# Last level of the block-triangular inversion shared between the Vector engine and GpSimd, with reused buffers for the products

A Trainium2 kernel in raw Bass, reviewed for correctness before it was run.

## The reference

~~~python
import numpy as np
import jax
import jax.numpy as jnp
def _softmax(x, axis=-1):
    return jax.nn.softmax(x, axis=axis)
def _gelu(x):
    return jax.nn.gelu(x, approximate=True)
def _silu(x):
    return jax.nn.silu(x)
def _sigmoid(x):
    return jax.nn.sigmoid(x)
def _layernorm(x, axis=-1, eps=1e-05):
    m = jnp.mean(x, axis=axis, keepdims=True)
    v = jnp.var(x, axis=axis, keepdims=True)
    return (x - m) / jnp.sqrt(v + eps)
def _scatter_add(tgt, idx, src, axis=0):
    return tgt.at[idx].add(src)
def _segment_sum(src, seg, n):
    return jax.ops.segment_sum(src, seg, n)
kernel_name = 'mk_seq_postln_d1_jaxref_r8_88e634'
def setup_inputs(seed: int=0):
    np.random.seed(seed)
    _w = jnp.asarray
    def _L0_attn_setup():
        import jax, jax.numpy as jnp
        import numpy as np
        B, T, D = (4, 256, 256)
        H = 8
        DK = D // H
        DV = D // H
        KCONV = 4
        L2_EPS = 1e-06
        RMS_EPS = 1e-05
        def short_conv_silu(x, w):
            t = x.shape[1]
            xp = jnp.pad(x, ((0, 0), (KCONV - 1, 0), (0, 0)))
            y = sum((xp[:, i:i + t, :] * w[:, i] for i in range(KCONV)))
            return jax.nn.silu(y)
        def l2norm(x):
            return x * jax.lax.rsqrt(jnp.sum(x * x, axis=-1, keepdims=True) + L2_EPS)
        def delta_rule(q, k, v, beta):
            q = q * q.shape[-1] ** (-0.5)
            qt = jnp.swapaxes(q, 0, 1)
            kt = jnp.swapaxes(k, 0, 1)
            vt = jnp.swapaxes(v, 0, 1)
            bt = jnp.swapaxes(beta, 0, 1)
            def step(S, inp):
                q_, k_, v_, b_ = inp
                u = b_[..., None] * (v_ - jnp.einsum('bhk,bhkv->bhv', k_, S))
                S = S + jnp.einsum('bhk,bhv->bhkv', k_, u)
                o = jnp.einsum('bhk,bhkv->bhv', q_, S)
                return (S, o)
            S0 = jnp.zeros((q.shape[0], q.shape[2], q.shape[3], v.shape[3]), q.dtype)
            _, o = jax.lax.scan(step, S0, (qt, kt, vt, bt))
            return jnp.swapaxes(o, 0, 1)
        key = jax.random.key(seed)
        ks = jax.random.split(key, 10)
        w = 0.02
        return {'hidden_states': jax.random.normal(ks[0], (B, T, D), jnp.float32), 'Wq': jax.random.normal(ks[1], (D, D), jnp.float32) * w, 'Wk': jax.random.normal(ks[2], (D, D), jnp.float32) * w, 'Wv': jax.random.normal(ks[3], (D, D), jnp.float32) * w, 'Wb': jax.random.normal(ks[4], (D, H), jnp.float32) * w, 'conv_q': jax.random.normal(ks[5], (D, KCONV), jnp.float32) * 0.3, 'conv_k': jax.random.normal(ks[6], (D, KCONV), jnp.float32) * 0.3, 'conv_v': jax.random.normal(ks[7], (D, KCONV), jnp.float32) * 0.3, 'norm_w': jnp.ones((DV,), jnp.float32), 'Wo': jax.random.normal(ks[8], (D, D), jnp.float32) * w}
    _L0_attn_in = _L0_attn_setup()
    def _L0_ffn_setup():
        import jax, jax.numpy as jnp
        import numpy as np
        H = 256
        I = 176
        E = 8
        K = 2
        B, S = (2, 256)
        key = jax.random.key(seed)
        k0, k1, k2, k3, k4 = jax.random.split(key, 5)
        scale = 1.0 / np.sqrt(H)
        x = jax.random.normal(k0, (B, S, H), dtype=jnp.float32)
        Wr = jax.random.normal(k1, (H, E), dtype=jnp.float32) * scale
        Wg = jax.random.normal(k2, (E, H, I), dtype=jnp.float32) * scale
        Wu = jax.random.normal(k3, (E, H, I), dtype=jnp.float32) * scale
        Wd = jax.random.normal(k4, (E, I, H), dtype=jnp.float32) * (1.0 / np.sqrt(I))
        return {'x': x, 'Wr': Wr, 'Wg': Wg, 'Wu': Wu, 'Wd': Wd}
    _L0_ffn_in = _L0_ffn_setup()
    _d = {'L0_attn_hidden_states': _L0_attn_in['hidden_states'], 'L0_attn_Wq': _L0_attn_in['Wq'], 'L0_attn_Wk': _L0_attn_in['Wk'], 'L0_attn_Wv': _L0_attn_in['Wv'], 'L0_attn_Wb': _L0_attn_in['Wb'], 'L0_attn_conv_q': _L0_attn_in['conv_q'], 'L0_attn_conv_k': _L0_attn_in['conv_k'], 'L0_attn_conv_v': _L0_attn_in['conv_v'], 'L0_attn_norm_w': _L0_attn_in['norm_w'], 'L0_attn_Wo': _L0_attn_in['Wo'], 'L0_ffn_Wr': _L0_ffn_in['Wr'], 'L0_ffn_Wg': _L0_ffn_in['Wg'], 'L0_ffn_Wu': _L0_ffn_in['Wu'], 'L0_ffn_Wd': _L0_ffn_in['Wd']}
    _x0 = _d['L0_attn_hidden_states']
    _d['L0_attn_hidden_states'] = jax.random.normal(jax.random.fold_in(jax.random.key(seed), 1), (4, 512, 256), dtype=_x0.dtype)
    del _x0
    return _d
def reference(L0_attn_hidden_states, L0_attn_Wq, L0_attn_Wk, L0_attn_Wv, L0_attn_Wb, L0_attn_conv_q, L0_attn_conv_k, L0_attn_conv_v, L0_attn_norm_w, L0_attn_Wo, L0_ffn_Wr, L0_ffn_Wg, L0_ffn_Wu, L0_ffn_Wd):
    def _L0_attn_ref(hidden_states, Wq, Wk, Wv, Wb, conv_q, conv_k, conv_v, norm_w, Wo):
        import jax, jax.numpy as jnp
        import numpy as np
        B, T, D = (4, 256, 256)
        H = 8
        DK = D // H
        DV = D // H
        KCONV = 4
        L2_EPS = 1e-06
        RMS_EPS = 1e-05
        def short_conv_silu(x, w):
            t = x.shape[1]
            xp = jnp.pad(x, ((0, 0), (KCONV - 1, 0), (0, 0)))
            y = sum((xp[:, i:i + t, :] * w[:, i] for i in range(KCONV)))
            return jax.nn.silu(y)
        def l2norm(x):
            return x * jax.lax.rsqrt(jnp.sum(x * x, axis=-1, keepdims=True) + L2_EPS)
        def delta_rule(q, k, v, beta):
            q = q * q.shape[-1] ** (-0.5)
            qt = jnp.swapaxes(q, 0, 1)
            kt = jnp.swapaxes(k, 0, 1)
            vt = jnp.swapaxes(v, 0, 1)
            bt = jnp.swapaxes(beta, 0, 1)
            def step(S, inp):
                q_, k_, v_, b_ = inp
                u = b_[..., None] * (v_ - jnp.einsum('bhk,bhkv->bhv', k_, S))
                S = S + jnp.einsum('bhk,bhv->bhkv', k_, u)
                o = jnp.einsum('bhk,bhkv->bhv', q_, S)
                return (S, o)
            S0 = jnp.zeros((q.shape[0], q.shape[2], q.shape[3], v.shape[3]), q.dtype)
            _, o = jax.lax.scan(step, S0, (qt, kt, vt, bt))
            return jnp.swapaxes(o, 0, 1)
        x = hidden_states
        q = short_conv_silu(x @ Wq, conv_q)
        k = short_conv_silu(x @ Wk, conv_k)
        v = short_conv_silu(x @ Wv, conv_v)
        b, t = (x.shape[0], x.shape[1])
        q = q.reshape(b, t, H, DK)
        k = k.reshape(b, t, H, DK)
        v = v.reshape(b, t, H, DV)
        q = l2norm(q)
        k = l2norm(k)
        beta = jax.nn.sigmoid(x @ Wb)
        o = delta_rule(q, k, v, beta)
        o = o * jax.lax.rsqrt(jnp.mean(o * o, axis=-1, keepdims=True) + RMS_EPS) * norm_w
        o = o.reshape(b, t, H * DV)
        return o @ Wo
    def _L0_ffn_ref(x, Wr, Wg, Wu, Wd):
        import jax, jax.numpy as jnp
        import numpy as np
        H = 256
        I = 176
        E = 8
        K = 2
        B, S = (2, 256)
        router_logits = jnp.einsum('bsh,he->bse', x, Wr)
        probs = jax.nn.softmax(router_logits.astype(jnp.float32), axis=-1)
        topk_w, topk_idx = jax.lax.top_k(probs, K)
        topk_w = topk_w / jnp.sum(topk_w, axis=-1, keepdims=True)
        onehot = jax.nn.one_hot(topk_idx, E, dtype=topk_w.dtype)
        combine = jnp.einsum('bsk,bske->bse', topk_w, onehot)
        g = jnp.einsum('bsh,ehi->besi', x, Wg)
        u = jnp.einsum('bsh,ehi->besi', x, Wu)
        h = jax.nn.silu(g) * u
        y = jnp.einsum('besi,eih->besh', h, Wd)
        out = jnp.einsum('bse,besh->bsh', combine.astype(x.dtype), y)
        return out
    x = L0_attn_hidden_states
    x = _layernorm(x + _L0_attn_ref(x, L0_attn_Wq, L0_attn_Wk, L0_attn_Wv, L0_attn_Wb, L0_attn_conv_q, L0_attn_conv_k, L0_attn_conv_v, L0_attn_norm_w, L0_attn_Wo), axis=-1)
    x = _layernorm(x + _L0_ffn_ref(x, L0_ffn_Wr, L0_ffn_Wg, L0_ffn_Wu, L0_ffn_Wd), axis=-1)
    return x
_drawn_inputs = setup_inputs
def setup_inputs(seed=0):
    import zlib
    import numpy as np
    out = dict(_drawn_inputs(seed))
    spreads = {'L0_attn_norm_w': (1.0, 0.2)}
    factors = {}
    for name, (base, spread) in spreads.items():
        noise = np.random.default_rng([zlib.crc32(name.encode()), seed]).standard_normal(out[name].shape)
        drawn = base * np.exp(spread * noise) if base else spread * noise
        out[name] = jnp.asarray(drawn.astype(out[name].dtype))
    for name, factor in factors.items():
        out[name] = (out[name] * factor).astype(out[name].dtype)
    return out
~~~

## The kernel before

This version passed the check below.

Parts that the change does not touch are left out, as marked.

~~~python
from contextlib import ExitStack
import concourse.bass as bass
from concourse import mybir
F32 = mybir.dt.float32
F32R = mybir.dt.float32r
F16 = mybir.dt.float16
I32 = mybir.dt.int32
ALU = mybir.AluOpType
ACT = mybir.ActivationFunctionType
AX = mybir.AxisListType
P = 128
B, T, D = 4, 512, 256
H, DH, TAPS = 8, 32, 4
HG, HL = 2, 4
C = 32
NC = T // C
G = HG * NC
KT = D // P
TT = T // P
E, I, TOP = 8, 176, 2
F = E * I
FT = F // P
BANK = 512
L2_EPS, RMS_EPS, LN_EPS = 1e-6, 1e-5, 1e-5
V_FLOOR = 1e-6
MAGIC = float(0x5F3759DF)
HT_CHUNKS = [(0, 4), (4, 8), (8, FT)]
NHT = len(HT_CHUNKS)
STEPS = TT * E + 4
DVE_PREPARE, DVE_MIX, DVE_EXPERTS = 14, 153, 25
def wide(ap):
    return ap.bitcast(F32)
def blocks(ap):
    return ap.rearrange("p (g i) -> p g i", i=C)
def along(ap, n):
    return ap.unsqueeze(2).broadcast_to((ap.shape[0], ap.shape[1], n))
def build(nc, x, wq, wk, wv, wb, cq, ck, cv, norm_w, wo, wr, wg, wu, wd, out):
    ctx = ExitStack()
    FIRST, LAST = 0, B - 1
    def sb(name, shape, dt=F32):
        return ctx.enter_context(nc.sbuf_tensor(name, shape, dt))
    def sem(name):
        return ctx.enter_context(nc.semaphore(name))
    with ctx:
        w_hi, w_lo = (sb(f"w_{s}", [P, KT, 3, D], F32R) for s in ("hi", "lo"))
        wb_hi, wb_lo = (sb(f"wb_{s}", [P, KT, P], F32R) for s in ("hi", "lo"))
        wo_hi, wo_lo = (sb(f"wo_{s}", [P, HG, D], F32R) for s in ("hi", "lo"))
        wr_hi, wr_lo = (sb(f"wr_{s}", [P, KT, E], F32R) for s in ("hi", "lo"))
        gu_hi, gu_lo = (sb(f"gu_{s}", [P, KT, E, 2 * I], F32R) for s in ("hi", "lo"))
        wd_hi, wd_lo = (sb(f"wd_{s}", [P, FT, D], F32R) for s in ("hi", "lo"))
        taps = sb("taps", [P, 3, HG, TAPS])
        norm_col = sb("norm_col", [P, 1])
# ... lines 53 to 55 left out
        before = sb("before", [P, E, E])
        xT_hi, xT_lo = (sb(f"xT_{s}", [P, KT, T], F32R) for s in ("hi", "lo"))
        y = sb("y", [P, 3, HG * T])
        tok = sb("tok", [P, 3, G * C])
        big = sb("big", [P, 2 * G * C])
        bd1, bd2 = (sb(f"bd{j}", [P, 2, G, HL, C], F16) for j in (1, 2))
        halves = [sb(f"halves{j}", [P, 2, G * C], F16) for j in range(2)]
        R_h = sb("R_h", [P, 2, G, 2 * C], F16)
        zb = sb("zb", [P, G * C])
        R = sb("R", [P, G, 2 * C])
        A = sb("A", [P, C * C])
        X = sb("X", [P, C * C])
# ... lines 68 to 73 left out
        stats, mv = sb("stats", [P, TT, 6]), sb("mv", [P, TT, 2])
        x2T_hi, x2T_lo = (sb(f"x2T_{s}", [P, KT, T], F32R) for s in ("hi", "lo"))
        cw = sb("cw", [P, TT, E])
        sg = sb("sg", [P, 2, I])
        h = sb("h", [P, F])
        hT_hi, hT_lo = (sb(f"hT_{s}", [P, 2, 4, P], F32R) for s in ("hi", "lo"))
        stats2, mv2 = sb("stats2", [P, TT, 6]), sb("mv2", [P, TT, 2])
        va2, rs2, rt2 = sb("va2", [P, TT]), sb("rs2", [P, TT]), sb("rt2", [P, TT])
        ri2 = sb("ri2", [P, TT], I32)
        xin = y[:, 0, :].rearrange("p (t n) -> p t n", t=TT)
        sq = y[:].rearrange("p j n -> p (j n)")
        btr = y[:, 2, 0:T]
        xres = y[:, 2, :].rearrange("p (t n) -> p t n", t=TT)
        v_scale = rs[:, 2 * G:2 * G + HG]
        so, ro, to, io = (a[:, 2 * G + HG:] for a in (ss, rs, rt, ri))
        kn, TTr, Mx, QeT = (tok[:, 0, :] for _ in range(4))
        qn, Qe = (tok[:, 1, :] for _ in range(2))
        knf, pt = (tok[:, 2, :] for _ in range(2))
        Mt, otok, of = (zb[:] for _ in range(3))
        Y = zb[:, 0:256]
        scratch = y[:, 1, :]
        pair, tie = (scratch[:, j * TT * E * E:(j + 1) * TT * E * E].rearrange("p (t e f) -> p t e f", t=TT, e=E) for j in range(2))
        rhs1 = big[:].rearrange("p (g n) -> p g n", n=2 * C)
        prod = big[:]
        wr_raw, wb_raw = (zb[:, j * KT * E:(j + 1) * KT * E].rearrange("p (k e) -> p k e", e=E) for j in range(2))
        S_new = zb[:, 0:HG * C].rearrange("p (r n) -> p r n", r=HG)
        lg, pr, rank = (scratch[:, 2 * TT * E * E + j * TT * E:2 * TT * E * E + (j + 1) * TT * E].rearrange("p (t e) -> p t e", e=E) for j in range(3))
        row = scratch[:, 2 * TT * E * E + 3 * TT * E:2 * TT * E * E + 3 * TT * E + 4 * TT].rearrange("p (j t) -> p j t", t=TT)
        Nst, PU = (big[:, j * G * C:(j + 1) * G * C].rearrange("p (g n) -> p g n", n=C) for j in range(2))
        on, sqo = big[:, 0:G * C], big[:, G * C:2 * G * C]
        x1 = xres
        WU_h = R[:].rearrange("p g n -> p (g n)").bitcast(F16).rearrange("p (s g n) -> p s g n", s=2, n=2 * C)
        rhs_h = [a.bitcast(F16).rearrange("p (g n) -> p g n", n=2 * C) for a in (A[:], zb[:])]
        S_h = A[:].bitcast(F16).rearrange("p (s r c n) -> p s r c n", s=2, r=HG, c=NC)
        of_hi, of_lo = (w[:].rearrange("p k t -> p (k t)") for w in (xT_hi, xT_lo))
        yout = x2
        wb_wide = A[:, 0:KT * P].rearrange("p (k n) -> p k n", k=KT)
        def pieces():
            for e in range(E):
                yield gu_hi[:, :, e, :], gu_lo[:, :, e, :], (wg[e], wu[e]), KT
            for f in range(0, FT, 2):
                n = min(2, FT - f)
                yield wd_hi[:, f:f + n, :], wd_lo[:, f:f + n, :], wd.rearrange("e i n -> (e i) n")[f * P:(f + n) * P, :], n
        PIECES = list(pieces())
        slots = [h[:, k * KT * 2 * I:(k + 1) * KT * 2 * I] for k in range(2)]
        def slot(j):
            hi = PIECES[j][0]
            n = hi.shape[1] * hi.shape[2]
            return slots[j % 2][:, 0:n].rearrange("p (t n) -> p t n", t=hi.shape[1])
        def loaded(j):
            return 16 * sum(2 if i < E else 1 for i in range(j % 2, j + 1, 2))
        BETWEEN = [range(0, 2), range(2, 6), range(6, 10), range(10, 14)]
        def earlier(b, k):
            return not isinstance(b, int) or b >= k
        TRANSPOSE_AT = {4: (0, 0), 7: (0, 1), 1: (1, 2)}
        EARLY = 2
        DOWN_AT = {5: (0, 0), 0: (1, 1), 2: (1, 2)}
        def due(table, n):
            t, e = divmod(n, E)
            if e in table and 0 <= t - table[e][0] < TT:
                return t - table[e][0], table[e][1]
            return None
        pa = ctx.enter_context(nc.psum_tensor("pa", [P, 4, BANK], F32))
        pg = [ctx.enter_context(nc.psum_tensor(f"pg{i}", [P, BANK], F32)) for i in range(2)]
        ph = ctx.enter_context(nc.psum_tensor("ph", [P, BANK], F32))
        py = ctx.enter_context(nc.psum_tensor("py", [P, BANK], F32))
        paf = pa[:].rearrange("p r n -> p (r n)")
        pa64 = paf.rearrange("p (g n) -> p g n", n=2 * C)
        names = """ld_x ld_res ld_small ld_w ld_slot0 ld_slot1 st_out
            const_ok split_ok stage_free zero_ok
            xT_ready xT_hi_done xT_lo_done proj_ready tap_done proj_free th_done silu_done tok_done
            sq_done rs_done norm_done bdKt_done knf_done rhs1_done bdK_done mm1_done pt_done A_done
            rhs_hi rhs_lo R_hi R_lo wl_done
            K_hi K_lo bdK_low Kt_hi Kt_lo bdKt_low T_hi T_lo bdT_low P_hi P_lo bdP_low
            M_hi M_lo bdM_low Q_hi Q_lo bdQe_low
            bdP_done inv_done mul_done TT_done bdT_done mm2_done wu_done mm4_done m_done n_done
            mm3_done qe_done pu_done mt_done bdM_done qet_done bdQe_done s_done rec_done o_ready
            otok_done sqo_done ro_done on_done of_done of_hi_done of_lo_done wo_ready x1_done pm_done down_done x2_done
            x2T_ready x2T_hi_done x2T_lo_done lg_ready lm_done exp_done cw_done
            gu_ready silu2_done h_done hT_ready hT_hi_done hT_lo_done y1_done out_ok
            roots_done dve_0 dve_p dve_a dve_m pool_a""".split()
        s = {n: sem(n) for n in names}
        PROJECT_AT = {1: 0, 2: 1, 3: 2, 4: 3, 5: 4, 6: 5, 8: 6}
        BETA_AT = 2
        CONVOLVE_AT = {3 + n: (2 * n, 2 * n + 1) for n in range(9)}
        EXPERT_AT = {c: 22 + c - 8 for c in range(8, NC - 1)}
        SHARE = 2
        TAIL = 29
        def bank_of(n):
            return 1 + (n + 2) % 3
        def steps(step, first, last):
            if step:
                for n in range(first, last):
                    step(n)
        block = ctx.enter_context(nc.Block())
        stage_loads = E + 1
        @block.sync
        def _(sp):
            def load_x(b):
                if b is not FIRST:
                    sp.wait_ge(s["rs_done"], b)
                sp.dma_start(xin[:], x[bass.ds(b, 1), :, :].rearrange("o (t p) n -> p (o t) n", p=P)).then_inc(s["ld_x"], 16)
            def load_res(b):
                if b is not LAST:
                    sp.wait_ge(s["sq_done"], 3 * (b + 2))
                else:
                    sp.wait_ge(s["x2_done"], b)
                sp.dma_start(xres[:], x[bass.ds(b, 1), :, :].rearrange("o (t p) n -> p (o t) n", p=P)).then_inc(s["ld_res"], 16)
            def store(b):
                sp.wait_ge(s["out_ok"], (b + 1))
                sp.dma_start(out[bass.ds(b, 1), :, :].rearrange("o (t p) n -> p (o t) n", p=P), yout[:]).then_inc(s["st_out"], 16)
            load_x(0)
            stage = big[:, 0:3 * KT * D].rearrange("p (t w n) -> p t w n", t=KT, w=3)
            for j, w in enumerate((wk, wq, wv)):
                sp.dma_start(stage[:, :, j, :], w.rearrange("(t p) n -> p t n", p=P)).then_inc(s["ld_w"], 16)
            sp.dma_start(wb_raw[:], wb.rearrange("(t p) n -> p t n", p=P)).then_inc(s["ld_small"], 16)
            for j, w in enumerate((ck, cq, cv)):
                sp.dma_start(taps[:, j, :, :], w.rearrange("(g p) n -> p g n", p=P)).then_inc(s["ld_small"], 16)
            for q in range(HL):
                sp.dma_start(norm_col[q * C:q * C + C, :], norm_w.rearrange("(p o) -> p o", o=1)).then_inc(s["ld_small"], 16)
            sp.dma_start(wr_raw[:], wr.rearrange("(t p) n -> p t n", p=P)).then_inc(s["ld_small"], 16)
            stage_o = big[:, 1536:1536 + HG * D].rearrange("p (g n) -> p g n", g=HG)
            sp.dma_start(stage_o, wo.rearrange("(g p) n -> p g n", p=P)).then_inc(s["ld_w"], 16)
            for j, (hi, lo, src, n) in enumerate(PIECES):
                if j >= 2:
                    sp.wait_ge(s["stage_free"], j - 1)
                if j < E:
                    for half, w in enumerate(src):
                        sp.dma_start(slot(j)[:, :, half * I:(half + 1) * I], w.rearrange("(t p) n -> p t n", p=P)).then_inc(s[f"ld_slot{j % 2}"], 16)
                else:
                    sp.dma_start(slot(j), src.rearrange("(t p) n -> p t n", p=P)).then_inc(s[f"ld_slot{j % 2}"], 16)
                if j == 1:
                    load_x(1)
            load_res(0)
            load_x(2)
            with sp.Fori(1, B - 2) as b:
                load_res(b)
                load_x(b + 2)
# ... lines 212 to 215 left out
            store(B - 1)
            sp.wait_ge(s["st_out"], 16 * B)
        @block.tensor
        def _(pe):
            def three(dst, a_hi, a_lo, b_hi, b_lo, first, last):
                pe.matmul(dst, a_hi, b_hi, start=first, stop=False)
                pe.matmul(dst, a_hi, b_lo, start=False, stop=False)
                return pe.matmul(dst, a_lo, b_hi, start=False, stop=last)
            def three16(dst, bd, g, high, low):
                b_hi, b_lo = (bd[:, part, g, :, :].rearrange("p h i -> p (h i)") for part in range(2))
                pe.matmul(dst, b_hi, high, start=True, stop=False)
                pe.matmul(dst, b_hi, low, start=False, stop=False)
                return pe.matmul(dst, b_lo, high, start=False, stop=True)
            def x_transposes(b):
                pe.wait_ge(s["ld_x"], 16 * (b + 1))
# ... lines 231 to 319 left out
            def router(b):
                pe.wait_ge(s["x2_done"], b + 1)
                for k in range(KT):
                    for t in range(TT):
# ... lines 324 to 385 left out
        def _(act):
# ... lines 387 to 391 left out
            def high(b, src, k, done):
                act.activation(halves[k][:, 0, :], src, ACT.Copy).then_inc(done, 1)
                act.wait_ge(done, b + 1)
            def x_split(b):
# ... lines 396 to 439 left out
            def take_solved(b, step, prepares):
                act.wait_ge(s["TT_done"], b + 1)
                high(b, TTr, 0, s["T_hi"])
                spread(bd1, halves[0], s["bdT_done"], SHARE)
# ... lines 444 to 553 left out
        def _(pool):
            def scale_v(b):
                pool.wait_ge(s["rs_done"], b + 1)
                pool.tensor_tensor(R[:, :, C:2 * C], blocks(tok[:, 2, :]), along(v_beta[:], C), ALU.mult).then_inc(s["norm_done"], 1)
            def normalise(b):
                k_rs, q_rs = rs[:, 0:G], rs[:, G:2 * G]
                pool.tensor_tensor(blocks(kn), blocks(tok[:, 0, :]), along(k_rs, C), ALU.mult).then_inc(s["norm_done"], 1)
                pool.wait_ge(s["norm_done"], 4 * b + 2)
                pool.tensor_tensor(R[:, :, 0:C], blocks(kn), along(nbeta[:], C), ALU.mult).then_inc(s["norm_done"], 1)
                pool.tensor_tensor(blocks(qn), blocks(tok[:, 1, :]), along(q_rs, C), ALU.mult).then_inc(s["norm_done"], 1)
            def low(b, src, k, before, done):
                pool.wait_ge(before, b + 1)
                pool.tensor_tensor(halves[k][:, 1, :], src, halves[k][:, 0, :], ALU.subtract).then_inc(done, 1)
            def low_starts(b):
                low(b, knf, 0, s["K_hi"], s["K_lo"])
                pool.wait_ge(s["rhs_hi"], b + 1)
                pool.tensor_tensor(rhs_h[1], rhs1, rhs_h[0], ALU.subtract).then_inc(s["rhs_lo"], 1)
                low(b, kn, 1, s["Kt_hi"], s["Kt_lo"])
                pool.wait_ge(s["R_hi"], b + 1)
                pool.tensor_tensor(R_h[:, 1, :, :], R[:], R_h[:, 0, :, :], ALU.subtract).then_inc(s["R_lo"], 1)
            def mask_p(b):
                pool.wait_ge(s["pt_done"], b + 1)
                pool.tensor_tensor(blocks(pt), blocks(pt), causal[:].unsqueeze(1).broadcast_to((P, G, C)), ALU.mult).then_inc(s["pm_done"], 1)
                low(b, pt, 1, s["P_hi"], s["P_lo"])
            def low_later(b):
                low(b, Mt, 0, s["M_hi"], s["M_lo"])
                low(b, QeT, 1, s["Q_hi"], s["Q_lo"])
            def normalise_o(b):
                pool.wait_ge(s["roots_done"], b + 2)
                pool.tensor_tensor(blocks(on), blocks(otok), along(ro, C), ALU.mult).then_inc(s["on_done"], 1)
            def low_of(b):
                pool.wait_ge(s["of_hi_done"], b + 1)
                pool.tensor_tensor(of_lo, of, wide(of_hi), ALU.subtract).then_inc(s["of_lo_done"], 1)
            own = [0]
            def settled(ins):
                own[0] += 1
                ins.then_inc(s["pool_a"], 1)
                pool.wait_ge(s["pool_a"], own[0])
            settled(pool.memset(ident[:], 0.0))
            settled(pool.affine_select(out=ident[:], in_=ident[:], compare_op=ALU.not_equal, fill=1.0, base=0, pattern=[[-1, P]], channel_multiplier=1))
            settled(pool.memset(causal[:], 1.0))
            for q in range(HL):
                rows = slice(q * C, q * C + C)
                settled(pool.affine_select(out=causal[rows], in_=causal[rows], compare_op=ALU.is_ge, fill=0.0, base=0, pattern=[[1, C]], channel_multiplier=-1))
            settled(pool.memset(before[:], 1.0))
            pool.affine_select(out=before[:], in_=before[:], compare_op=ALU.is_gt, fill=0.0, base=0, pattern=[[1, E], [-1, E]], channel_multiplier=0).then_inc(s["const_ok"], 1)
            def low_parts(part):
                for j in BETWEEN[part]:
                    pool.wait_ge(s["mul_done"], j + 1)
                    pool.tensor_tensor(PIECES[j][1], slot(j), wide(PIECES[j][0]), ALU.subtract).then_inc(s["stage_free"], 1)
            def body(b, prepares, first=False):
                mask_p(b)
                if first:
                    low_parts(1)
                    low_parts(2)
                low_later(b)
                normalise_o(b)
                if prepares:
                    scale_v(b + 1)
                low_of(b)
                if prepares:
                    normalise(b + 1)
                if first:
                    low_parts(3)
                if prepares:
                    low_starts(b + 1)
            scale_v(0)
            normalise(0)
            low_starts(0)
            low_parts(0)
            body(0, True, True)
            with pool.Fori(1, B - 1) as b:
                body(b, True)
            body(B - 1, False)
        @block.vector
        def _(dve):
            class Own:
                def __init__(self, semaphore, per_batch):
                    self.sem, self.per, self.n, self.b = semaphore, per_batch, 0, 0
                def begin(self, b, n=0):
                    self.b, self.n = b, n
                def __call__(self, ins):
                    self.n += 1
                    ins.then_inc(self.sem, 1)
                    return self.n
                def wait(self, k=None):
                    dve.wait_ge(self.sem, self.per * self.b + (self.n if k is None else k))
            own_p, own, own_m = Own(s["dve_p"], DVE_PREPARE), Own(s["dve_a"], DVE_MIX), Own(s["dve_m"], DVE_EXPERTS)
            def rsqrt(o, a, i, t, r, done=None):
                o(dve.tensor_scalar(i, a.bitcast(I32), 1, None, ALU.logical_shift_right))
                o.wait()
                o(dve.tensor_scalar(i, i, -1.0, MAGIC, ALU.mult, ALU.add))
                guess = i.bitcast(F32)
                for step in range(3):
                    o.wait()
                    o(dve.scalar_tensor_tensor(t, guess, -0.5, guess, ALU.mult, ALU.mult))
                    o.wait()
                    o(dve.tensor_tensor(t, t, a, ALU.mult))
                    o.wait()
                    ins = dve.scalar_tensor_tensor(r, t, 1.5, guess, ALU.add, ALU.mult)
                    if step == 2 and done:
                        ins.then_inc(done, 1)
                        return
                    o(ins)
                    guess = r
                o.wait()
            def moments(o, st, m, var):
                o(dve.tensor_tensor(m[:, :, 0], st[:, :, 1], st[:, :, 4], ALU.add))
                o(dve.tensor_tensor(m[:, :, 1], st[:, :, 1], st[:, :, 4], ALU.subtract))
                o(dve.tensor_tensor(var, st[:, :, 2], st[:, :, 5], ALU.add))
                o.wait()
                o(dve.tensor_scalar(var, var, 1.0 / D, LN_EPS, ALU.mult, ALU.add))
                o(dve.scalar_tensor_tensor(m[:, :, 1], m[:, :, 1], 0.25, m[:, :, 1], ALU.mult, ALU.mult))
                o(dve.tensor_scalar(m[:, :, 0], m[:, :, 0], 0.5, None, ALU.mult))
                o.wait()
                o(dve.tensor_tensor(var, var, m[:, :, 1], ALU.add))
                o.wait()
            def spread_low(b, dst, k, before, done):
                dve.wait_ge(before, b + 1)
                spread_blocks(dst, k, 1, 0, done)
            def spread_blocks(dst, k, part, first, done=None):
                for q in range(first, HL):
                    rows = slice(q * C, q * C + C)
                    last = dve.tensor_copy(dst[rows, part, :, q, :], blocks(halves[k][rows, part, :]))
                if done:
                    last.then_inc(done, 1)
# ... lines 680 to 687 left out
            def convolve(b, part):
                n, tap = divmod(part, TAPS - 1)
                (j, hg), shift = divmod(n, HG), tap + 1
                if tap == 0:
                    dve.wait_ge(s["tap_done"], 6 * b + n + 1)
                else:
                    own_p.wait()
                at = y[:, j, hg * T + shift:(hg + 1) * T]
                ins = dve.scalar_tensor_tensor(at, pa[:, bank_of(n + 1), 0:T - shift], taps[:, j, hg, TAPS - 1 - shift:TAPS - shift], at, ALU.mult, ALU.add)
                if shift == TAPS - 1:
                    ins.then_inc(s["proj_free"], 1)
                else:
                    own_p(ins)
                if n == 2 * HG - 1 and shift == TAPS - 1:
                    dve.wait_ge(s["th_done"], b + 1)
                    own_p(dve.tensor_scalar(beta[:], th[:], 0.5, 0.5, ALU.mult, ALU.add))
                    own_p(dve.tensor_scalar(nbeta[:], th[:], -0.5, -0.5, ALU.mult, ALU.add))
            def sum_squares(o, b):
                for j in range(2):
                    dve.wait_ge(s["sq_done"], 3 * b + j + 1)
                    o(dve.tensor_reduce(ss[:, j * G:(j + 1) * G], blocks(sq[:, j * 1024:(j + 1) * 1024]), AX.X, ALU.add))
                dve.wait_ge(s["sq_done"], 3 * b + 3)
                pairs = v_sum[:].unsqueeze(1).broadcast_to((P, C // HG, HG))
                o(dve.transpose(v_row[:], pairs))
                o.wait()
                o(dve.tensor_reduce(v_all[:], v_row[:], AX.X, ALU.add))
                o.wait()
                o(dve.transpose(v_row[:], v_all[:].broadcast_to((P, C))))
                o(dve.tensor_scalar(ss[:, 0:2 * G], ss[:, 0:2 * G], L2_EPS, None, ALU.add))
                o.wait()
                o(dve.tensor_scalar(ss[:, 2 * G:2 * G + HG], v_row[:, 0:HG], 1.0 / (T * DH), V_FLOOR, ALU.mult, ALU.add))
            def scales(b):
                dve.wait_ge(s["roots_done"], b + 1)
                dve.tensor_tensor(v_beta[:].rearrange("p (r c) -> p r c", r=HG), beta[:].rearrange("p (r c) -> p r c", r=HG), along(v_scale, NC), ALU.mult)
                dve.tensor_scalar(rs[:, G:2 * G], rs[:, G:2 * G], float(DH) ** -0.5, None, ALU.mult).then_inc(s["rs_done"], 1)
            def to_tokens(b, j):
                dve.wait_ge(s["silu_done"], 3 * b + j + 1)
                dve.transpose(tok[:, j, :], y[:, j, :]).then_inc(s["tok_done"], 1)
            def k_to_channels(b):
                dve.wait_ge(s["norm_done"], 4 * b + 2)
                dve.transpose(knf, kn).then_inc(s["knf_done"], 1)
            def to_channels(b):
                dve.wait_ge(s["norm_done"], 4 * b + 3)
                dve.transpose(rhs1[:, :, 0:C], R[:, :, 0:C]).then_inc(s["rhs1_done"], 1)
                dve.wait_ge(s["norm_done"], 4 * (b + 1))
                dve.transpose(rhs1[:, :, C:2 * C], blocks(qn)).then_inc(s["rhs1_done"], 1)
            A3, X3 = (m[:].rearrange("p (i j) -> p i j", j=C) for m in (A, X))
            def cube(at, rows, size):
                return prod[:, at:at + rows * size * size].rearrange("p (i c j) -> p i c j", c=size, j=size)
            def Y3(k, size):
                return Y[:, k * size * size:(k + 1) * size * size].rearrange("p (i j) -> p i j", j=size)
            def take_a(b):
                dve.wait_ge(s["mm1_done"], b + 1)
                dve.transpose(A[:].rearrange("p (i j) -> p i j", j=C), pa64[:, :, 0:C].rearrange("p g i -> p i g")).then_inc(s["A_done"], 1)
            def invert(b, step):
                own.begin(b)
                dve.wait_ge(s["A_done"], b + 1)
                own(dve.tensor_copy(X[:, C::2 * C + 2], A[:, C::2 * C + 2]))
                size = 2
                while size < C:
                    pairs = C // (2 * size)
                    rows = min(size, 8)
                    each = rows * size * size
                    for half in range(2):
                        for r0 in range(0, size, rows):
                            step(size)
                            own.wait()
                            for k in range(pairs):
                                lo, hi = 2 * k * size, (2 * k + 1) * size
                                at = slice(hi + r0, hi + r0 + rows)
                                if half == 0:
                                    left, right = A3[:, at, lo:hi], X3[:, lo:hi, lo:hi]
                                else:
                                    left, right = X3[:, at, hi:hi + size], Y3(k, size)
                                k4 = (P, rows, size, size)
                                own(dve.tensor_tensor(cube(k * each, rows, size), left.unsqueeze(2).broadcast_to(k4), right.rearrange("p j c -> p c j").unsqueeze(1).broadcast_to(k4), ALU.mult))
                            step(size)
                            own.wait()
                            for k in range(pairs):
                                lo, hi = 2 * k * size, (2 * k + 1) * size
                                o3 = Y3(k, size)[:, r0:r0 + rows, :] if half == 0 else X3[:, hi + r0:hi + r0 + rows, lo:hi]
                                own(dve.tensor_reduce(o3, cube(k * each, rows, size), AX.X, ALU.add))
                    size *= 2
                own.wait()
                dve.wait_ge(s["R_lo"], b + 1)
                dve.transpose(blocks(TTr).rearrange("p g i -> p i g"), X3[:]).then_inc(s["TT_done"], 1)
            def take_m(b, step):
                dve.wait_ge(s["T_hi"], b + 1)
                dve.tensor_tensor(halves[0][:, 1, :], TTr, halves[0][:, 0, :], ALU.subtract).then_inc(s["T_lo"], 1)
                spread_blocks(bd1, 0, 0, SHARE)
                spread_low(b, bd1, 0, s["T_lo"], s["bdT_low"])
                steps(step, 18, 20)
                for r in range(4):
                    dve.wait_ge(s["wu_done"], 4 * b + r + 1)
                    gs = slice(8 * r, 8 * r + 8)
                    dve.tensor_tensor(WU_h[:, 1, gs, :], pa64[:, gs, :], WU_h[:, 0, gs, :], ALU.subtract).then_inc(s["wl_done"], 1)
                for r in range(4):
                    dve.wait_ge(s["mm4_done"], 4 * b + r + 1)
                    gs = slice(8 * r, 8 * r + 8)
                    dve.tensor_tensor(blocks(Mx)[:, gs, :], pa64[:, gs, 0:C], eye[:].unsqueeze(1).broadcast_to((P, 8, C)), ALU.add).then_inc(s["m_done"], 1)
                spread_blocks(bd2, 1, 0, SHARE)
                spread_low(b, bd2, 1, s["P_lo"], s["bdP_low"])
                dve.wait_ge(s["m_done"], 4 * (b + 1))
                dve.transpose(Mt, Mx).then_inc(s["mt_done"], 1)
            def recurrence(b, step, prepares):
                for r in range(4):
                    dve.wait_ge(s["mm3_done"], 4 * b + r + 1)
                    gs = slice(8 * r, 8 * r + 8)
                    dve.tensor_tensor(blocks(Qe)[:, gs, :], pa64[:, gs, 0:C], blocks(qn)[:, gs, :], ALU.add).then_inc(s["qe_done"], 1)
                dve.wait_ge(s["qe_done"], 4 * (b + 1))
                dve.transpose(QeT, Qe).then_inc(s["qet_done"], 1)
# ... lines 799 to 806 left out
                for c in range(NC - 1):
                    if c == 0:
                        own(dve.tensor_copy(S_new[:], N4[:, :, 0, :]))
                        own(dve.tensor_copy(S_h[:, 0, :, 1, :], N4[:, :, 0, :]))
                    else:
                        dve.wait_ge(s["rec_done"], (NC - 2) * b + c)
                        at = (c % 2) * HG * C
                        product = pa[:, 0, at:at + HG * C].rearrange("p (r n) -> p r n", r=HG)
                        own(dve.tensor_tensor(S_h[:, 0, :, c + 1, :], product, N4[:, :, c, :], ALU.add))
                        own(dve.tensor_tensor(S_new[:], product, N4[:, :, c, :], ALU.add))
                    own.wait()
                    dve.tensor_tensor(S_h[:, 1, :, c + 1, :], S_new[:], S_h[:, 0, :, c + 1, :], ALU.subtract).then_inc(s["s_done"], 1)
# ... lines 819 to 827 left out
            def take_output(b):
                for hg in range(HG):
                    dve.wait_ge(s["o_ready"], HG * b + hg + 1)
                    dve.wait_ge(s["pu_done"], 4 * (b + 1))
                    gs = slice(hg * NC, (hg + 1) * NC)
                    dve.tensor_tensor(blocks(otok)[:, gs, :], pa[:, 2 + hg, :].rearrange("p (c n) -> p c n", n=C), PU[:, gs, :], ALU.add).then_inc(s["otok_done"], 1)
            def roots(b):
                own(dve.scalar_tensor_tensor(o_eps[:], v_scale, RMS_EPS, v_scale, ALU.mult, ALU.mult))
# ... lines 836 to 845 left out
            def layer_norm(b):
                dve.wait_ge(s["ld_res"], 16 * (b + 1))
                for t in range(TT):
                    dve.wait_ge(s["wo_ready"], TT * b + t + 1)
                    ins = dve.tensor_tensor(x1[:, t, :], pa[:, t, 0:D], xres[:, t, :], ALU.add)
                    if t == TT - 1:
                        ins.then_inc(s["x1_done"], 1)
                    else:
                        first = own(ins)
# ... lines 855 to 864 left out
                for t in range(TT):
                    ins = dve.tensor_scalar(x2[:, t, :], x1[:, t, :], mv[:, t, 0:1], ro[:, t:t + 1], ALU.subtract, ALU.mult)
                ins.then_inc(s["x2_done"], 1)
            def x2_low(b):
                for k in range(KT):
                    dve.wait_ge(s["x2T_hi_done"], KT * b + k + 1)
                    dve.tensor_tensor(x2T_lo[:, k, :], pa[:, k, :], wide(x2T_hi[:, k, :]), ALU.subtract).then_inc(s["x2T_lo_done"], 1)
            def route(b):
# ... lines 873 to 876 left out
                own.wait()
                dve.tensor_tensor(lg[:], logits, row[:, 0, :].unsqueeze(2).broadcast_to(k3), ALU.subtract).then_inc(s["lm_done"], 1)
                dve.wait_ge(s["exp_done"], b + 1)
                own(dve.tensor_reduce(row[:, 1, :], pr[:], AX.X, ALU.add))
# ... lines 881 to 900 left out
                own.wait()
                dve.tensor_tensor(cw[:], rank[:], row[:, 2, :].unsqueeze(2).broadcast_to(k3), ALU.mult).then_inc(s["cw_done"], 1)
                assert b is LAST or own.n == DVE_MIX, own.n
            def experts(m, n):
# ... lines 905 to 908 left out
                if t < TT:
                    if t:
                        dve.wait_ge(s["hT_ready"], NHT * (TT * m + t - 1) + min(((e + 1) * I - 1) // (4 * P) + 1, NHT))
                    dve.wait_ge(s["silu2_done"], TT * E * m + n + 1)
                    dve.scalar_tensor_tensor(h[:, e * I:(e + 1) * I], pg[e % 2][:, I:2 * I], cw[:, t, e:e + 1], sg[:, e % 2, :], ALU.mult, ALU.mult).then_inc(s["h_done"], 1)
                if due(TRANSPOSE_AT, n):
                    t, j = due(TRANSPOSE_AT, n)
# ... lines 916 to 919 left out
                if n % E == 3 and n > E:
                    t = n // E - 1
                    dve.wait_ge(s["down_done"], NHT * (TT * m + t + 1))
                    dve.tensor_tensor(yout[:, t, :], py[:, 0:D], x2[:, t, :], ALU.add).then_inc(s["y1_done"], 1)
                    dve.wait_ge(s["y1_done"], TT * m + t + 1)
                    own_m(dve.bn_stats(stats2[:, t, :], yout[:, t, :]))
                if n == STEPS - 1:
# ... lines 927 to 929 left out
                    for u in range(TT):
                        ins = dve.tensor_scalar(yout[:, u, :], yout[:, u, :], mv2[:, u, 0:1], rs2[:, u:u + 1], ALU.subtract, ALU.mult)
                        if u < TT - 1:
                            own_m(ins)
                    ins.then_inc(s["out_ok"], 1)
                    assert own_m.n == DVE_EXPERTS, own_m.n
            dve.memset(bd1[:], 0.0)
# ... lines 937 to 952 left out
            dve.tensor_copy(wr_hi[:], wr_raw[:])
            dve.tensor_scalar(stage_o, stage_o, norm_col[:], None, ALU.mult).then_inc(k0, 1)
            dve.wait_ge(k0, 2)
            dve.tensor_copy(wo_hi[:], stage_o)
# ... lines 957 to 963 left out
            def body(b, prepares, step):
                place = iter(range(EARLY, 18))
                stage = iter(range(20))
                def within_inversion(size):
                    if size == 2 and next(stage) % 3:
                        return
# ... lines 970 to 1032 left out
NAMES = ["hidden_states", "Wq", "Wk", "Wv", "Wb", "conv_q", "conv_k", "conv_v", "norm_w", "Wo"]
_INS = [f"L0_attn_{n}" for n in NAMES] + [f"L0_ffn_{n}" for n in ("Wr", "Wg", "Wu", "Wd")]
def kernel(**inputs):
# ... lines 1036 to 1040 left out
    for name in _INS:
        a = np.ascontiguousarray(inputs[name])
        arrays[f"in_{name}"] = a
        args.append(nc.dram_tensor(f"in_{name}", a.shape, mybir.dt.from_np(a.dtype), kind="ExternalInput").ap())
    args.append(nc.dram_tensor("out_x", (B, T, D), F32, kind="ExternalOutput").ap())
# ... lines 1046 to 1048 left out
~~~

## The change

The change takes the last doubling step of the 32 by 32 triangular inversion (blocks of 16) and splits its multiplications between VectorE and GpSimd, which would otherwise idle there. It skips the quarter products that are known to be zero because the diagonal blocks are lower triangular. GpSimd's products go into the idle `y[:, 1:3, :]` and into half of `big`, and one VectorE product goes into the idle `halves[0]`. Four new semaphores hand the pieces over, and the last batch's residual load waits until the inversion is done with `y`.

~~~diff
--- before.py
+++ after.py
@@ -93,9 +93,9 @@
         Y = zb[:, 0:256]
         scratch = y[:, 1, :]
         pair, tie = (scratch[:, j * TT * E * E:(j + 1) * TT * E * E].rearrange("p (t e f) -> p t e f", t=TT, e=E) for j in range(2))
         rhs1 = big[:].rearrange("p (g n) -> p g n", n=2 * C)
-        prod = big[:]
+        prod = big[:, :]
         wr_raw, wb_raw = (zb[:, j * KT * E:(j + 1) * KT * E].rearrange("p (k e) -> p k e", e=E) for j in range(2))
         S_new = zb[:, 0:HG * C].rearrange("p (r n) -> p r n", r=HG)
         lg, pr, rank = (scratch[:, 2 * TT * E * E + j * TT * E:2 * TT * E * E + (j + 1) * TT * E].rearrange("p (t e) -> p t e", e=E) for j in range(3))
         row = scratch[:, 2 * TT * E * E + 3 * TT * E:2 * TT * E * E + 3 * TT * E + 4 * TT].rearrange("p (j t) -> p j t", t=TT)
@@ -150,16 +150,34 @@
             mm3_done qe_done pu_done mt_done bdM_done qet_done bdQe_done s_done rec_done o_ready
             otok_done sqo_done ro_done on_done of_done of_hi_done of_lo_done wo_ready x1_done pm_done down_done x2_done
             x2T_ready x2T_hi_done x2T_lo_done lg_ready lm_done exp_done cw_done
             gu_ready silu2_done h_done hT_ready hT_hi_done hT_lo_done y1_done out_ok
-            roots_done dve_0 dve_p dve_a dve_m pool_a""".split()
+            roots_done quarter_done y_top_done pool_y_done pool_x_done dve_0 dve_p dve_a dve_m pool_a""".split()
         s = {n: sem(n) for n in names}
         PROJECT_AT = {1: 0, 2: 1, 3: 2, 4: 3, 5: 4, 6: 5, 8: 6}
         BETA_AT = 2
         CONVOLVE_AT = {3 + n: (2 * n, 2 * n + 1) for n in range(9)}
         EXPERT_AT = {c: 22 + c - 8 for c in range(8, NC - 1)}
         SHARE = 2
         TAIL = 29
+        A3, X3 = (m[:].rearrange("p (i j) -> p i j", j=C) for m in (A, X))
+        pool_prod = y[:, 1:3, :].rearrange("p j n -> p (j n)")
+        x_top_prod = halves[0][:].rearrange("p s n -> p (s n)").bitcast(F32)
+        S, Q = C // 2, C // 4
+        def Y3(k, size):
+            return Y[:, k * size * size:(k + 1) * size * size].rearrange("p (i j) -> p i j", j=size)
+        def cube(buffer, at, rows, columns, depth):
+            return buffer[:, at:at + rows * columns * depth].rearrange("p (i c j) -> p i c j", c=columns, j=depth)
+        def multiply(eng, out4, left, right):
+            k4 = out4.shape
+            return eng.tensor_tensor(out4, left.unsqueeze(2).broadcast_to(k4), right.rearrange("p j c -> p c j").unsqueeze(1).broadcast_to(k4), ALU.mult)
+        def y_cubes(buffer):
+            return cube(buffer, 0, Q, Q, S), cube(buffer, Q * Q * S, Q, Q, Q)
+        def y_products(eng, buffer, r0):
+            left, right = y_cubes(buffer)
+            rows = slice(S + r0, S + r0 + Q)
+            return (multiply(eng, left, A3[:, rows, 0:S], X3[:, 0:S, 0:Q]),
+                    multiply(eng, right, A3[:, rows, Q:S], X3[:, Q:S, Q:S]))
         def bank_of(n):
             return 1 + (n + 2) % 3
         def steps(step, first, last):
             if step:
@@ -176,9 +194,9 @@
             def load_res(b):
                 if b is not LAST:
                     sp.wait_ge(s["sq_done"], 3 * (b + 2))
                 else:
-                    sp.wait_ge(s["x2_done"], b)
+                    sp.wait_ge(s["TT_done"], b + 1)
                 sp.dma_start(xres[:], x[bass.ds(b, 1), :, :].rearrange("o (t p) n -> p (o t) n", p=P)).then_inc(s["ld_res"], 16)
             def store(b):
                 sp.wait_ge(s["out_ok"], (b + 1))
                 sp.dma_start(out[bass.ds(b, 1), :, :].rearrange("o (t p) n -> p (o t) n", p=P), yout[:]).then_inc(s["st_out"], 16)
@@ -574,8 +592,14 @@
             def mask_p(b):
                 pool.wait_ge(s["pt_done"], b + 1)
                 pool.tensor_tensor(blocks(pt), blocks(pt), causal[:].unsqueeze(1).broadcast_to((P, G, C)), ALU.mult).then_inc(s["pm_done"], 1)
                 low(b, pt, 1, s["P_hi"], s["P_lo"])
+            def invert(b):
+                pool.wait_ge(s["quarter_done"], b + 1)
+                y_products(pool, pool_prod, Q)[-1].then_inc(s["pool_y_done"], 1)
+                pool.wait_ge(s["y_top_done"], b + 1)
+                x_low = cube(prod, 0, Q, S, S)
+                multiply(pool, x_low[:, :, :, 0:Q], X3[:, S + Q:C, S:S + Q], Y3(0, S)[:, 0:Q, :]).then_inc(s["pool_x_done"], 1)
             def low_later(b):
                 low(b, Mt, 0, s["M_hi"], s["M_lo"])
                 low(b, QeT, 1, s["Q_hi"], s["Q_lo"])
             def normalise_o(b):
@@ -604,8 +628,10 @@
             def body(b, prepares, first=False):
                 mask_p(b)
                 if first:
                     low_parts(1)
+                invert(b)
+                if first:
                     low_parts(2)
                 low_later(b)
                 normalise_o(b)
                 if prepares:
@@ -730,45 +756,70 @@
                 dve.wait_ge(s["norm_done"], 4 * b + 3)
                 dve.transpose(rhs1[:, :, 0:C], R[:, :, 0:C]).then_inc(s["rhs1_done"], 1)
                 dve.wait_ge(s["norm_done"], 4 * (b + 1))
                 dve.transpose(rhs1[:, :, C:2 * C], blocks(qn)).then_inc(s["rhs1_done"], 1)
-            A3, X3 = (m[:].rearrange("p (i j) -> p i j", j=C) for m in (A, X))
-            def cube(at, rows, size):
-                return prod[:, at:at + rows * size * size].rearrange("p (i c j) -> p i c j", c=size, j=size)
-            def Y3(k, size):
-                return Y[:, k * size * size:(k + 1) * size * size].rearrange("p (i j) -> p i j", j=size)
             def take_a(b):
                 dve.wait_ge(s["mm1_done"], b + 1)
                 dve.transpose(A[:].rearrange("p (i j) -> p i j", j=C), pa64[:, :, 0:C].rearrange("p g i -> p i g")).then_inc(s["A_done"], 1)
             def invert(b, step):
                 own.begin(b)
                 dve.wait_ge(s["A_done"], b + 1)
                 own(dve.tensor_copy(X[:, C::2 * C + 2], A[:, C::2 * C + 2]))
                 size = 2
-                while size < C:
+                while size < S:
                     pairs = C // (2 * size)
-                    rows = min(size, 8)
-                    each = rows * size * size
                     for half in range(2):
-                        for r0 in range(0, size, rows):
-                            step(size)
-                            own.wait()
-                            for k in range(pairs):
-                                lo, hi = 2 * k * size, (2 * k + 1) * size
-                                at = slice(hi + r0, hi + r0 + rows)
-                                if half == 0:
-                                    left, right = A3[:, at, lo:hi], X3[:, lo:hi, lo:hi]
-                                else:
-                                    left, right = X3[:, at, hi:hi + size], Y3(k, size)
-                                k4 = (P, rows, size, size)
-                                own(dve.tensor_tensor(cube(k * each, rows, size), left.unsqueeze(2).broadcast_to(k4), right.rearrange("p j c -> p c j").unsqueeze(1).broadcast_to(k4), ALU.mult))
-                            step(size)
-                            own.wait()
-                            for k in range(pairs):
-                                lo, hi = 2 * k * size, (2 * k + 1) * size
-                                o3 = Y3(k, size)[:, r0:r0 + rows, :] if half == 0 else X3[:, hi + r0:hi + r0 + rows, lo:hi]
-                                own(dve.tensor_reduce(o3, cube(k * each, rows, size), AX.X, ALU.add))
+                        step(size)
+                        own.wait()
+                        for k in range(pairs):
+                            lo, mid, end = 2 * k * size, (2 * k + 1) * size, (2 * k + 2) * size
+                            products = cube(prod, k * size ** 3, size, size, size)
+                            if half == 0:
+                                own(multiply(dve, products, A3[:, mid:end, lo:mid], X3[:, lo:mid, lo:mid]))
+                            else:
+                                own(multiply(dve, products, X3[:, mid:end, mid:end], Y3(k, size)))
+                        step(size)
+                        own.wait()
+                        for k in range(pairs):
+                            lo, mid, end = 2 * k * size, (2 * k + 1) * size, (2 * k + 2) * size
+                            o3 = Y3(k, size) if half == 0 else X3[:, mid:end, lo:mid]
+                            ins = dve.tensor_reduce(o3, cube(prod, k * size ** 3, size, size, size), AX.X, ALU.add)
+                            if (2 * size, half, k) == (S, 1, pairs - 1):
+                                ins.then_inc(s["quarter_done"], 1)
+                            else:
+                                own(ins)
                     size *= 2
+                YS = Y3(0, S)
+                def sum_y(buffer, r0):
+                    left, right = y_cubes(buffer)
+                    own(dve.tensor_reduce(YS[:, r0:r0 + Q, 0:Q], left, AX.X, ALU.add))
+                    return dve.tensor_reduce(YS[:, r0:r0 + Q, Q:S], right, AX.X, ALU.add)
+                step(S)
+                own.wait()
+                dve.wait_ge(s["quarter_done"], b + 1)
+                for ins in y_products(dve, prod, 0):
+                    own(ins)
+                step(S)
+                own.wait()
+                sum_y(prod, 0).then_inc(s["y_top_done"], 1)
+                step(S)
+                own.wait()
+                dve.wait_ge(s["y_top_done"], b + 1)
+                x_top = cube(x_top_prod, 0, Q, S, Q)
+                own(multiply(dve, x_top, X3[:, S:S + Q, S:S + Q], YS[:, 0:Q, :]))
+                step(S)
+                dve.wait_ge(s["pool_y_done"], b + 1)
+                own(sum_y(pool_prod, Q))
+                step(S)
+                own.wait()
+                own(dve.tensor_reduce(X3[:, S:S + Q, 0:S], x_top, AX.X, ALU.add))
+                x_low = cube(prod, 0, Q, S, S)
+                own(multiply(dve, x_low[:, :, :, Q:S], X3[:, S + Q:C, S + Q:C], YS[:, Q:S, :]))
+                step(S)
+                own.wait()
+                dve.wait_ge(s["pool_x_done"], b + 1)
+                own(dve.tensor_reduce(X3[:, S + Q:C, 0:S], x_low, AX.X, ALU.add))
+                step(S)
                 own.wait()
                 dve.wait_ge(s["R_lo"], b + 1)
                 dve.transpose(blocks(TTr).rearrange("p g i -> p i g"), X3[:]).then_inc(s["TT_done"], 1)
             def take_m(b, step):
~~~

## The check

The check is the build for the chip, then a run in the instruction-level simulator with its race detector on. The run must end, and the outputs must be finite and agree with the reference within bounds. The ways it can end:

A. it passes
B. a data race: two accesses to the same memory (SBUF, PSUM or DRAM) that nothing orders, a PSUM bank conflict among them
C. a semaphore race: a wait that different increments can meet, or an increment or clear that is not ordered with a wait and can change what the wait sees
D. deadlock or hang: instructions wait on each other for ever, whether the build finds the cycle, the simulator stops, or the run times out
E. NaN or inf turns up in an output or on the way
F. wrong values: finite, but they differ from the reference by more than the check allows
G. a read of memory that was never written or still holds another tile's data, or an access out of bounds
H. the build refuses the kernel: no space, an operand or instruction that the hardware rules do not allow, or a check of the builder such as low-precision accumulation
I. the chip stops the program with an error

## The review, before the run

**Algebra and shapes.** `S, Q = 16, 8`. X11 is lower triangular, so Y columns 0:8 need depth 16 and columns 8:16 need only j = 8..15. `y_products` does exactly this. X21 top needs X22[0:8, 0:8] and Y[0:8], which is `x_top`. The bottom rows need depth 16. GpSimd fills `x_low[:, :, :, 0:Q]` and VectorE fills `Q:S`, so every reduced element has been written.

**Sizes.** The y cubes take 1024 + 512 = 1536 columns, and `pool_prod` and `big` have 2048 each. `x_low` is 8·16·16 = 2048, all of `big`. `x_top` is 1024 fp32, exactly `halves[0]` viewed as F32. Y is 256 columns. Each operand keeps three free dimensions, as the old VectorE multiply did.

**Own counter.** The old inversion made 1 + 32 + 16 + 8 + 8 = 65 counted instructions. The new one makes 1 + 32 + 16 + 7 up to `quarter_done`. It then adds 2 products, 1 in the first `sum_y`, 1 for `x_top`, 2 for the second `sum_y`, and 3 more, which is 65. `DVE_MIX` = 153 still holds.

**New semaphores.** Each gets one increment per batch and is waited at `b + 1`. About 110 names is below the 256 on the core, of which some are reserved.

**`y[:, 1:3, :]`.** Earlier users are the squares, the residual with `x1`, and the routing scratch. VectorE has waited for or executed all of them before `quarter_done`, on which GpSimd waits. Later users are the next batch's projections, which the tables place in the recurrence, behind ACT's `act.wait_ge(s["TT_done"], b + 1)`. `load_x` writes only `y[:, 0, :]`. Ordinary residual loads wait for the next batch's `sq_done`. The last one would have collided, and now has `sp.wait_ge(s["TT_done"], b + 1)`. The earlier stores do not depend on this load.

**`halves[0]`.** It held K. Both spreads are consumed by mm1 before `A_done`. ACT rewrites it for T only after `TT_done`, which follows the reduce of `x_top`.

**`big`.** GpSimd writes after `y_top_done`, issued by the second reduce that read `prod`. The two engines then write interleaved but disjoint runs of 8. Concurrent loads into `stage[:, :, j, :]` already have interleaved footprints.

**X and Y.** GpSimd reads Y rows 0:8 while VectorE writes rows 8:16. GpSimd reads X rows 24:32, columns 16:24, while VectorE writes rows 16:24. VectorE writes rows 24:32 only after `pool_x_done`. GpSimd's reads of A and X11 end before `pool_y_done`.

**Same-engine dependencies.** The Trainium skill's VectorE page says program order does not make a read after write safe. Each dependent pair has `own.wait()` or a named wait. The one omitted `own.wait()`, before the second `sum_y`, precedes writes to untouched Y rows and reads of GpSimd data. `pool_y_done` sits only on the second of two GpSimd products. The skill's GPSIMD page describes each core finishing its share before starting the next instruction, so this covers both. `rs_done` covers `v_beta` in the same way on VectorE.

**Interleaved expert steps.** The last level calls `step` 7 times instead of 8. Counting 2 + 4 + 4 + 7 = 17 calls against the 16 places of `range(EARLY, 18)`, place 17 still falls before the transpose.

**Least trusted: the new wait cycle.** VectorE waits for `pool_y_done`. GpSimd gets there only after `mask_p`, which needs ACT's `P_hi`, and in batch 0 after `low_parts(1)`. If ACT produced `P_hi` or pieces 2 to 5 only after `TT_done`, this would hang. ACT's order is not shown.

`take_m` reads P's high half without waiting on `P_hi`, after waiting on `T_hi` and `wu_done`, which fits an early `P_hi`. P's low half sits in GpSimd's first call of the body. `invert` sits between parts 1 and 2, as if to follow ACT's order. Even with `P_hi` behind expert step 17, VectorE has run step 15 before it blocks, which frees the double-buffered `pg` and `sg`. `R_hi` must already precede `TT_done`, because the old code waited on `R_lo` there.

Numerics stay fp32, with only the dropped zero terms changed.

Chances: A 81%, B 5%, C 1%, D 8%, E 1%, F 2%, G 1%, H 1%, I 0%.

Forecast: A

## The result

The version passed the check.

## Which parts matter

Each of these was run through the same check:

- the change without its part at lines 734 to 771 (from `A3, X3 = (m[:].rearrange("p (i j) -> p i j", j=C) for m in (A, X))`) of the kernel before: deadlocked ("DeadlockException: Deadlock detected! / simulate(): machine quiescent with 41 timeline(s) still parked — deadlock: /   core 0 I-294: parked on SemWait { wait: SyncWait { sync_type: semaphore, id: 157, ant_name: Some("bdT_done"), wait_mode: sem_ge_imm, wait_value: Some(1), wait_reg: None }, receive_overhead_ns: 12 }")

## Why

The check passed, so no cycle, race or value error showed in that run. The lines below account for this, as far as they are printed.

**Handover of the finished quarters.** On VectorE, the last size-8 reduce issues `ins.then_inc(s["quarter_done"], 1)`. The test `(2 * size, half, k) == (S, 1, pairs - 1)` is true once per batch. GpSimd waits `pool.wait_ge(s["quarter_done"], b + 1)` before reading `X3` and `A3`.

The run with the VectorE part left out shows the dependence. GpSimd's `invert(b)` was still there, but no line incremented `quarter_done`. In GpSimd's order this wait stands after `mask_p` and `low_parts(1)`, and before `low_parts(2)` and `low_later`. The holder would be VectorE, so GpSimd could not pass.

The message as printed shows one of 41 parked timelines, a wait on `bdT_done`, value 1. The old VectorE inversion waits on none of the new semaphores, so that stop must come by another route. One visible route starts at `stage_free`, which stays at 6 after pieces 0 to 5. Piece 8 needs `sp.wait_ge(s["stage_free"], j - 1)`, that is 7. Whether this is what stopped `bdT_done` depends on lines left out.

**The two products buffers.** GpSimd fills `pool_prod`, and VectorE reduces it only after `dve.wait_ge(s["pool_y_done"], b + 1)`. `big` is first VectorE's own `prod`. GpSimd writes its half of `x_low` there after `y_top_done`, which sits on the second reduce of the old contents. The halves are j = 0..7 and j = 8..15, and `pool_x_done` stands before the reduce that reads both. Without that wait the reduce could read what `big` held before in place of GpSimd's products (not run).

**The last residual load.** `pool_prod` uses 1536 columns: all 1024 of `y[:, 1, :]` and the first 512 of `y[:, 2, :]`, where `xres` lies. The other batches load it after the next batch's squares. The last batch has no next one. Its old wait, `x2_done` at 3, allows the load before or during inversion 3, a conflict with GpSimd's products (not run). The new `sp.wait_ge(s["TT_done"], b + 1)` places it after the inversion.

**`halves[0]`.** ACT rewrites it for T after `act.wait_ge(s["TT_done"], b + 1)`. `TT_done` follows `own.wait()`, which covers the reduce of `x_top`.

**Reads after writes on VectorE.** `x_top` reads Y rows 0:8 after `y_top_done`. The reduce of `pool_prod` writes Y rows 8:16. The `own.wait()` after it precedes the multiply that reads `YS[:, Q:S, :]`.

**Counts and values.** Old and new inversions both count 65 instructions, so `DVE_MIX` = 153 holds. Columns 0:8 of Y use depth 16 and columns 8:16 use j = 8..15. The omitted terms multiply zeros of the lower triangular X11, and those left out of `x_top` zeros of X22.

**Not settled.** ACT's order and most of the body are left out. The pass shows that `P_hi` arrives in time, but not which line makes it so. No run isolates the changed residual wait or the placement of `invert`.

## On a chip

The pass leaves open the time on a chip: the Trainium skill's SBUF page says a VectorE instruction with two SBUF inputs and a GpSimd instruction that reads SBUF exclude each other, and the new products on both engines are of these kinds. `pool_y_done` on only the second GpSimd product is supported by the GPSIMD page, where a core finishes its share before starting the next instruction and completion needs all eight. Nothing shown is a run on a chip.

## The review in hindsight

The forecast of A was right. The deciding work was to follow each reused buffer to its other users. That covered the last residual load, found to need `sp.wait_ge(s["TT_done"], b + 1)`, along with the interleaved halves of `big` and the 65 counted instructions that keep 153 true.

The place it trusted least, the wait of VectorE for `pool_y_done`, was well chosen, and the pass answers it. ACT's order is left out above, so inference from `take_m` and from the placement of `invert` was the best available.

There is one real gap. It looked for a cycle mainly in the direction VectorE waits for GpSimd. In batch 0 GpSimd's new wait on `quarter_done` also holds back `low_parts(2)`, and with it `stage_free` and the loads of pieces 8 onward. It did not ask whether anything VectorE does before `quarter_done` needs those pieces. The printed lines `if first: low_parts(2)` after `invert(b)` and `sp.wait_ge(s["stage_free"], j - 1)` raise that question. The run with the part left out shows that a GpSimd stuck there ends in a deadlock.

## What to carry to other kernels

When work moves to a second engine, check the handshake in both directions: what the helper waits for, and everything queued behind it that other engines need. The run with the producer's half left out deadlocked, and the one parked wait in the message as printed is on an older semaphore, `bdT_done`, not one of the new ones, so trace back from a reported wait to the first missing increment. Where a same-engine dependence remains on VectorE, keep a wait or an explicit drain on it: the Trainium skill's VectorE page says program order alone does not make a read after write safe.
